# A change to a kernel

A Trainium2 kernel in raw Bass. Each change is traced through the code before it is run; then its result is given, and at the end why.

## The inputs

From the reference program:

~~~python
kernel_name = 'mk_early_fusion_d1_tok_img1024_r4_9099bf'
~~~

The reference program's inputs, by name, type and shape:

~~~text
x: float32 [16, 64, 256, 4]
txt: float32 [16, 32, 256]
L0_tok_Wq_w: float32 [64, 64]
L0_tok_Wq_b: float32 [64]
L0_tok_Wk_w: float32 [64, 64]
L0_tok_Wk_b: float32 [64]
L0_tok_Wv_w: float32 [64, 64]
L0_tok_Wv_b: float32 [64]
L0_tok_w_bias: float32 [256, 256]
L0_tok_out_w: float32 [256, 256]
L0_tok_out_b: float32 [256]
L0_tok_ln_g: float32 [256]
L0_tok_ln_b: float32 [256]
L0_tok_local_mask: bool [256, 256]
L0_attn_Wq: float32 [256, 256]
L0_attn_bq: float32 [256]
L0_attn_Wk: float32 [256, 256]
L0_attn_bk: float32 [256]
L0_attn_Wv: float32 [256, 256]
L0_attn_bv: float32 [256]
L0_attn_Wo: float32 [256, 256]
L0_attn_bo: float32 [256]
L0_ffn_W_exp: float32 [256, 1024]
L0_ffn_b_exp: float32 [1024]
L0_ffn_up_weights: float32 [10, 512, 2, 2]
L0_ffn_up_bias: float32 [1024]
L0_ffn_down_weights: float32 [10, 512, 2, 2]
L0_ffn_W_con: float32 [1024, 256]
L0_ffn_b_con: float32 [256]
L0_ffn_down_bias: float32 [256]
~~~

## The kernel

This version passes the check below. Parts that the changes do not touch are left out, as marked.

~~~python
from contextlib import ExitStack
import concourse.bass as bass
import numpy as np
from concourse import mybir
ALU = mybir.AluOpType
ACT = mybir.ActivationFunctionType
F32 = mybir.dt.float32
F32R = mybir.dt.float32r
BF16 = mybir.dt.bfloat16
U8 = mybir.dt.uint8
U32 = mybir.dt.uint32
AX_X = mybir.AxisListType.X
P = 128
BATCH, C, L, H = 16, 64, 256, 4
LT = 32
S = L + LT
D = C * H
NH, HD = 16, 16
HID = 1024
STAGES = 10
TILES = BATCH * L // P + BATCH * LT // P
IMG_TILES = BATCH * L // P
EPS = 1e-5
MASKED = -1e30
KEEP = 3e38
SLOTS_Q = (0, 0, 0, 1, 1, 2)
SLOTS_K = (0, 1, 2, 0, 1, 0)
SR = HD * len(SLOTS_Q)
NPARTS = 3
M_COLS = 2 * NH + 4
# ... lines 31 to 36 stand in the diff
FF_STEPS = TILES * P // FF_TOK
IN_BLOCK = 7
PATHS = 8 * (2 * P - 2)
def stage_columns(stage, inputs_free):
    n = 2 ** (IN_BLOCK - stage) if inputs_free else 2 ** (stage + 1)
    return 8 * (n - 2), n
class Batch:
    def __init__(self, n, half, parity):
        self.n, self.half, self.parity = n, half, parity
        self.fixed = isinstance(n, int)
class Turn:
    def __init__(self, loop, start, count=BATCH):
        self.loop, self.start, self.count = loop, start, count
    def is_step(self, n):
        return self.loop is None and self.start == n
    def batch(self, lag):
        c = self.start - lag
        if self.loop is None:
            return Batch(c, c // 2, c % 2) if 0 <= c < self.count else None
        return Batch(self.loop * 2 + c, self.loop + c // 2, c % 2)
def run_steps(eng, step, peel, count, lags, first=0):
    for i in range(first, peel):
        step(Turn(None, i, count))
    with eng.Fori(0, (count - peel) // 2) as loop:
        for u in range(2):
            step(Turn(loop, peel + u, count))
    for i in range(count, count + lags):
        step(Turn(None, i, count))
def wait_since(eng, sem, value):
    if isinstance(value, int) and value <= 0:
        return
    eng.wait_ge(sem, value)
def apart(eng, passed):
    eng.sem_inc(passed, 1)
def split_product(pe, out, a, b, start=True, stop=True, check=False):
    pe.matmul(out, a[0], b[0], start=start, stop=False, skip_group_check=check)
    pe.matmul(out, a[0], b[1], start=False, stop=False, skip_group_check=check)
    return pe.matmul(out, a[1], b[0], start=False, stop=stop, skip_group_check=check)
def build(nc, io):
    ctx = ExitStack()
    with ctx:
        def sb(name, shape, dt=F32, where=ctx):
            return where.enter_context(nc.sbuf_tensor(name, shape, dt))
        def sem(name):
            return ctx.enter_context(nc.semaphore(name))
        class K:
            pass
        k = K()
        k.io = io
        k.sem, k.sb = sem, sb
        k.psum = ctx.enter_context(nc.psum_tensor("psum", [P, 8, 512], F32))
        k.passed_sp, k.passed_dve, k.passed_pool = sem("passed_sp"), sem("passed_dve"), sem("passed_pool")
        k.h_all = sb("h_all", [P, TILES, D])
        k.h_ready = sem("h_ready")
        k.h_done = sem("h_done")
        k.stat_txt = sb("stat_txt", [LT, BATCH, 2])
        k.ident = sb("ident", [P, P])
        k.ident_bf = sb("ident_bf", [P, P], BF16)
        k.mask_q = sb("mask_q", [P, 512], BF16)
        k.mask_txt = sb("mask_txt", [P, LT], BF16)
        k.keep_txt = sb("keep_txt", [P, LT])
        k.half_neg = sb("half_neg", [P, 64])
        k.rows = sb("rows", [P, 7, D])
        k.w_att = [sb(f"w_att_{x}", [P, 4, 2, D], F32R) for x in ("hi", "lo")]
        k.b_qk = sb("b_qk", [P, 2, 2])
        with ExitStack() as early:
            k.table = {x: sb(f"table_{x}", [P, HID * D // P], F32, early) for x in ("up", "dn")}
            k.fold_dn = [sb(f"fold_dn_{i}", [P, 8, D], F32, early) for i in range(2)]
        k.w_up = [sb(f"w_up_{x}", [P, 2, 8, P], F32R) for x in ("hi", "lo")]
        k.w_dn = [sb(f"w_dn_{x}", [P, 8, D], F32R) for x in ("hi", "lo")]
        k.b_gelu = sb("b_gelu", [P, 8])
        k.parts_dram = nc.dram_tensor("parts_dram", (2, 2, NPARTS, HD, 8, 2 * S), BF16, kind="Internal").ap()
        k.mrow_dram = nc.dram_tensor("mrow_dram", (2, NPARTS, M_COLS, P), BF16, kind="Internal").ap()
# ... lines 110 to 116 stand in the diff
            k.w_out = [sb(f"w_out_{x}", [P, 2, D], F32R, mixing) for x in ("hi", "lo")]
            mixing_phase = mix_tokens(nc, k, mixing)
            preparing = prepare(nc, k, mixing)
        with ExitStack() as own:
            feeding = feed_forward(nc, k, own)
        with ExitStack() as own:
            attending = attend(nc, k, own)
            run_phases(nc, preparing, mixing_phase, attending, feeding)
def run_phases(nc, *phases):
    with nc.Block() as block:
        @block.sync
        def _(sp):
            for phase in phases:
                phase["sync"](sp)
        @block.scalar
        def _(act):
            for phase in phases:
                phase["scalar"](act)
        @block.vector
        def _(dve):
            for phase in phases:
                phase["vector"](dve)
        @block.tensor
        def _(pe):
            for phase in phases:
                phase["tensor"](pe)
        @block.gpsimd
        def _(pool):
            for phase in phases:
                phase["gpsimd"](pool)
def prepare(nc, k, own):
    sb, sem, io = lambda n, s, d=F32: k.sb(n, s, d, own), k.sem, k.io
    cols = {"up": UP_COLS, "dn": D}
    fold = {"up": [sb(f"fold_up_{i}", [P, 8, UP_COLS]) for i in range(2)], "dn": k.fold_dn}
    table = {x: k.table[x][:, 0:PATHS] for x in cols}
    cross = sb("cross", [P, N_CROSS, UP_COLS])
# ... lines 153 to 158 stand in the diff
    raw_mask = sb("raw_mask", [P, 2, L // 4], U32)
    masked_ew = sb("masked_ew", [P, 2, L])
    raw_bq = sb("raw_bq", [P, 1])
    raw_bqk = sb("raw_bqk", [P, 2, 2])
    up_bias = sb("up_bias", [P, 8])
    txt = sb("txt", [P, 4, D])
    txt_stats = sb("txt_stats", [P, 4, 6])
    txt_mv = sb("txt_mv", [P, 4, 2])
    txt_ve = sb("txt_ve", [P, 4])
    k.txt_rn = sb("txt_rn", [P, 4, 2])
    k.zeroed = sem("raw_zeroed")
    coef_in = sem("coef_in")
    fold_in = {x: sem(f"fold_in_{x}") for x in cols}
    table_in = {x: sem(f"table_in_{x}") for x in cols}
    path_steps = {x: sem(f"path_steps_{x}") for x in cols}
    block_ps = {x: sem(f"block_ps_{x}") for x in cols}
    crossed = sem("crossed")
    folded = sem("folded")
    tok_in, att_in, out_in, ew_in, small_in, txt_in = (
        sem(x) for x in ("tok_in", "att_in", "out_in", "ew_in", "small_in", "txt_in"))
    split_hi, k.split_lo = sem("split_hi"), sem("split_lo")
    mask_steps, tri_copied = sem("mask_steps"), sem("tri_copied")
    ew_masked, small_done = sem("ew_masked"), sem("small_done")
    stats_txt, k.rn_txt, k.stat_moved = sem("stats_txt"), sem("rn_txt"), sem("stat_moved")
    up_turned, up_hi, k.up_lo, dn_hi, k.dn_lo = (
# ... lines 184 to 201 stand in the diff
        sp.dma_start(txt[:], io["txt"].rearrange("(t p) d -> p t d", p=P)).then_inc(txt_in, 16)
# ... lines 203 to 220 stand in the diff
            if n == 5:
                k.mix_first["x_hi"](act)
            if x == "dn" and i == 0:
                act.wait_ge(fold_in[x], 16)
            for f in range(8):
                if i:
                    act.wait_ge(folded, 8 * order[x, i - 1] + (f ^ bit) + 1)
                elif x == "up":
                    act.wait_ge(block_ps["up"], (f ^ bit) + 1)
                wait_since(act, folded, 8 * n + f + 1 - N_CROSS)
                act.activation(cross[:, f % N_CROSS, 0:cols[x]], unit(x, i, f ^ bit), ACT.Copy,
                               scale=coef[x][:, s - IN_BLOCK, f, 1:2]).then_inc(crossed, 1)
        act.wait_ge(ew_masked, 1)
        act.activation(k.ew[:], masked_ew[:], ACT.Exp).then_inc(act_done, 1)
        act.wait_ge(block_ps["dn"], 8)
        act.activation(k.w_dn[0][:].rearrange("p f c -> p (f c)"), k.psum[:, 0:4].rearrange("p b c -> p (b c)"),
                       ACT.Copy).then_inc(dn_hi, 1)
        for a in range(2):
            act.wait_ge(up_turned, a + 1)
            act.activation(k.w_up[0][:, a].rearrange("p c q -> p (c q)"),
                           k.psum[:, 4 + 2 * a:6 + 2 * a].rearrange("p b c -> p (b c)"), ACT.Copy).then_inc(up_hi, 1)
    def vector(dve):
        def multiply_paths(x):
            free_in = x == "dn"
            stages = list(range(IN_BLOCK))[::-1] if free_in else list(range(IN_BLOCK))
            dve.wait_ge(table_in[x], 16)
            at, n = stage_columns(stages[0], free_in)
            for i, s in enumerate(stages[1:]):
                to, m = stage_columns(s, free_in)
                if i:
                    dve.wait_ge(path_steps[x], i)
                before = table[x][:, at:at + 8 * n].rearrange("p (f n) -> p f n", f=8)
                if free_in:
                    before, split = before.unsqueeze(3).broadcast_to([P, 8, n, 2]), "p (f n b) -> p f n b"
                else:
                    before, split = before.unsqueeze(2).broadcast_to([P, 8, 2, n]), "p (f b n) -> p f b n"
                dve.tensor_tensor(table[x][:, to:to + 8 * m].rearrange(split, f=8, b=2), before,
                                  table[x][:, to:to + 8 * m].rearrange(split, f=8, b=2), ALU.mult).then_inc(path_steps[x], 1)
                at, n = to, m
        dve.memset(raw_tok[:], 0.0).then_inc(k.zeroed, 1)
# ... lines 261 to 269 stand in the diff
            if n == 4:
                multiply_paths("dn")
            if n == 5:
                dve.wait_ge(txt_in, 16)
                for t in range(4):
                    dve.bn_stats(txt_stats[:, t], txt[:, t]).then_inc(stats_txt, 1)
                dve.wait_ge(stats_txt, 4)
                for t in range(4):
                    dve.bn_aggr(txt_mv[:, t], txt_stats[:, t]).then_inc(stats_txt, 1)
            for f in range(8):
                dve.wait_ge(crossed, 8 * n + (f | 1 if (x, i) == ("up", 0) else f) + 1)
                if i:
                    dve.wait_ge(folded, 8 * order[x, i - 1] + f + 1)
                elif x == "up":
                    dve.wait_ge(block_ps["up"], f + 1)
                dve.scalar_tensor_tensor(
                    out=fold[x][(i + 1) % 2][:, f, :], in0=unit(x, i, f), scalar=coef[x][:, s - IN_BLOCK, f, 0:1],
                    in1=cross[:, f % N_CROSS, 0:cols[x]], op0=ALU.mult, op1=ALU.add).then_inc(folded, 1)
        dve.wait_ge(small_in, 48)
        dve.wait_ge(folded, 8 * (order["up", LAST] + 1))
        dve.tensor_tensor(k.b_gelu[:], fold["up"][(LAST + 1) % 2][:, :, D], up_bias[:], ALU.add).then_inc(k.dn_lo, 1)
        dve.wait_ge(dn_hi, 1)
        dve.tensor_tensor(k.w_dn[1][:].rearrange("p f c -> p (f c)"), k.psum[:, 0:4].rearrange("p b c -> p (b c)"),
                          k.w_dn[0][:].bitcast(F32).rearrange("p f c -> p (f c)"), ALU.subtract).then_inc(k.dn_lo, 1)
        for a in range(2):
            dve.wait_ge(up_hi, a + 1)
            flat = lambda w: w[:, a].rearrange("p c q -> p (c q)")
            dve.tensor_tensor(flat(k.w_up[1]), k.psum[:, 4 + 2 * a:6 + 2 * a].rearrange("p b c -> p (b c)"),
                              flat(k.w_up[0]).bitcast(F32), ALU.subtract).then_inc(k.up_lo, 1)
    def tensor(pe):
        def through_block(x, f):
            at, n = stage_columns(IN_BLOCK - 1 if x == "up" else 0, x == "dn")
            out = k.psum[:, f, 0:UP_COLS] if x == "up" else k.psum[:, f // 2, D * (f % 2):D * (f % 2) + D]
            pe.matmul(out, table[x][:, at + n * f:at + n * (f + 1)], fold[x][0 if x == "up" else (LAST + 1) % 2][:, f, :],
                      start=True, stop=True).then_inc(block_ps[x], 1)
        pe.wait_ge(path_steps["up"], IN_BLOCK - 1)
        pe.wait_ge(fold_in["up"], 16)
        for f in range(8):
            through_block("up", f)
        pe.wait_ge(path_steps["dn"], IN_BLOCK - 1)
        pe.wait_ge(folded, 8 * (order["dn", LAST] + 1))
        for f in range(8):
            through_block("dn", f)
        pe.wait_ge(folded, 8 * (order["up", LAST] + 1))
        pe.wait_ge(mask_steps, 2)
        for a in range(2):
            for f in range(8):
                last = pe.transpose(k.psum[:, 4 + 2 * a + f // 4, P * (f % 4):P * (f % 4) + P],
                                    fold["up"][(LAST + 1) % 2][:, f, P * a:P * a + P], k.ident[:])
            last.then_inc(up_turned, 1)
    def gpsimd(pool):
        pool.memset(k.ident[:], 1.0).then_inc(mask_steps, 1)
        pool.wait_ge(mask_steps, 1)
        pool.affine_select(out=k.ident[:], in_=k.ident[:], compare_op=ALU.is_equal, fill=0.0, base=0,
                           pattern=[[-1, P]], channel_multiplier=1).then_inc(mask_steps, 1)
        pool.memset(k.mask_q[:], 0.0)
        pool.memset(k.keep_txt[:], KEEP).then_inc(mask_steps, 1)
        pool.wait_ge(mask_steps, 3)
        pool.tensor_scalar(k.ident_bf[:], k.ident[:], 1.0, 0.0, ALU.mult, ALU.add).then_inc(mask_steps, 1)
        pool.affine_select(out=k.mask_q[:].rearrange("p (r k) -> p r k", r=4),
                           in_=k.mask_q[:].rearrange("p (r k) -> p r k", r=4), compare_op=ALU.is_ge,
                           fill=MASKED, base=0, pattern=[[0, 4], [-1, P]], channel_multiplier=1).then_inc(mask_steps, 1)
        for j in range(4):
            pool.wait_ge(mask_steps, 5 + j)
            pool.affine_select(out=k.keep_txt[LT * j:LT * j + LT], in_=k.keep_txt[LT * j:LT * j + LT],
                               compare_op=ALU.is_ge, fill=0.0, base=0, pattern=[[1, LT]],
                               channel_multiplier=-1).then_inc(mask_steps, 1)
        pool.wait_ge(mask_steps, 9)
        pool.memset(k.mask_txt[:], 0.0).then_inc(tri_copied, 1)
        for j in range(4):
            pool.wait_ge(tri_copied, 1 + j)
# ... lines 341 to 355 stand in the diff
        k.mix_first["x_lo"](pool)
        pool.wait_ge(stats_txt, 8)
        pool.wait_ge(k.zeroed, 3)
        pool.tensor_scalar(txt_ve[:], txt_mv[:, :, 1], 1.0, EPS, ALU.mult, ALU.add).then_inc(small_done, 1)
        pool.tensor_scalar(k.txt_rn[:, :, 1], txt_mv[:, :, 0], -1.0, 0.0, ALU.mult, ALU.add).then_inc(small_done, 1)
        pool.wait_ge(small_done, 2)
        pool.tensor_tensor(k.txt_rn[:, :, 0], txt_ve[:], k.half_neg[:, 0:4], ALU.pow).then_inc(k.rn_txt, 1)
        pool.wait_ge(k.rn_txt, 1)
        pool.tensor_tensor(k.txt_rn[:, :, 1], k.txt_rn[:, :, 1], k.txt_rn[:, :, 0], ALU.mult).then_inc(k.rn_txt, 1)
        pool.wait_ge(small_in, 48)
        pool.tensor_scalar(k.b_qk[:, 0], raw_bqk[:, 0], HD ** -0.5, 0.0, ALU.mult, ALU.add)
        pool.tensor_scalar(k.b_qk[:, 1], raw_bqk[:, 1], 1.0, 0.0, ALU.mult, ALU.add).then_inc(small_done, 1)
        pool.tensor_tensor(k.rows[:, 5], k.rows[:, 5], k.rows[:, 6], ALU.add).then_inc(small_done, 1)
        pool.wait_ge(att_in, 64)
        for w in range(4):
            split(k.w_att[0][:, w], k.w_att[1][:, w], raw_att[:, w], 4 + w)
    return {"sync": sync, "scalar": scalar, "vector": vector, "tensor": tensor, "gpsimd": gpsimd}
OUT_B, LN_G, LN_B, ATT_BV, ATT_BO, FF_B = range(6)
def mix_tokens(nc, k, own):
    sb, sem, io = lambda n, s, d=F32: k.sb(n, s, d, own), k.sem, k.io
    x_raw = sb("x_raw", [P, 2, 2, L])
    x_hi = sb("x_hi", [P, 2, 2, L], F32R)
    x_lo = sb("x_lo", [P, 2, 2, L], F32R)
    xt_raw = sb("xt_raw", [P, 2, 2, D])
    xtb = sb("xtb", [P, 2, D])
    ek = sb("ek", [P, 2, 2, D])
    ekv = sb("ekv", [P, 2, 2, D])
    eq = sb("eq", [P, 512])
    den = sb("den", [P, 512])
    rec = sb("rec", [P, 512])
    y = sb("y", [P, 2, L])
    y_hi = sb("y_hi", [P, 2, L], F32R)
    y_lo = sb("y_lo", [P, 2, L], F32R)
    h1 = sb("h1", [P, 2, D])
    st1 = sb("st1", [P, 2, 6])
    mv1 = sb("mv1", [P, 2, 2])
    ve1 = sb("ve1", [P, 2])
    rn1 = sb("rn1", [P, 2, 2])
    z = sb("z", [P, 2, D])
    zg = sb("zg", [P, 2, D])
    x_loaded = [sem(f"x_loaded{i}") for i in range(2)]
    xt_loaded = [sem(f"xt_loaded{i}") for i in range(2)]
    names = ("x_hi_ready x_lo_ready q_ps kv_ps ek_ready nd_ps den_ready rec_ready "
             "y_hi_ready y_lo_ready out_ps xtb_ready st1_ready mv1_ready ve1_ready rstd1_ready rn1_ready "
             "z_ready zg_ready").split()
    s = {n: sem("mix_" + n) for n in names}
    k.ekv_ready, k.eq_ready, k.y_ready, k.h1_ready = (sem("mix_" + n) for n in ("ekv_ready", "eq_ready", "y_ready", "h1_ready"))
    QB, KVB, OUTB = 0, 1, 5
    NUMB, DENB = (3, 6), (4, 7)
    bank = lambda i: k.psum[:, i]
    def row(i):
        return k.rows[:, i].unsqueeze(1).broadcast_to([P, 2, D])
    def round_x(act, b):
        act.wait_ge(x_loaded[b.parity], (b.half + 1) * 16)
        wait_since(act, s["q_ps"], b.n - 1)
        act.activation(x_hi[:, b.parity], x_raw[:, b.parity], ACT.Copy).then_inc(s["x_hi_ready"], 1)
    def rest_x(pool, b):
        pool.wait_ge(s["x_hi_ready"], b.n + 1)
        wait_since(pool, s["q_ps"], b.n - 1)
        pool.tensor_tensor(x_lo[:, b.parity], x_raw[:, b.parity], x_hi[:, b.parity].bitcast(F32),
                           ALU.subtract).then_inc(s["x_lo_ready"], 1)
    def starts(b):
        return b and b.fixed and b.n == 0
    first = Batch(0, 0, 0)
    k.mix_first = {"x_hi": lambda act: round_x(act, first), "x_lo": lambda pool: rest_x(pool, first)}
    def sync(sp):
        def step(turn):
            if b := turn.batch(0):
                wait_since(sp, s["x_lo_ready"], b.n - 1)
                apart(sp, k.passed_sp)
                sp.dma_start(x_raw[:, b.parity].rearrange("p a l -> p (a l)"), io["x"][b.n] if b.fixed else
                             io["x"][bass.ds(b.n, 1)].rearrange("o p c -> (o p) c")).then_inc(x_loaded[b.parity], 16)
            if b := turn.batch(3):
                wait_since(sp, s["xtb_ready"], b.n - 1)
                apart(sp, k.passed_sp)
                src = io["xt"][bass.ds(b.n, 1)].rearrange("o (t p) d -> p (o t) d", p=P)
                sp.dma_start(xt_raw[:, b.parity], src).then_inc(xt_loaded[b.parity], 16)
        run_steps(sp, step, 6, BATCH, 3)
    def scalar(act):
        act.wait_ge(k.split_lo, 3)
        def step(turn):
# ... lines 437 to 448 left out
            if b := turn.batch(1):
                act.wait_ge(s["kv_ps"], b.n + 1)
                wait_since(act, s["nd_ps"], b.n - 1)
                act.activation(ek[:, b.parity].rearrange("p t (a c) -> p t a c", a=2),
                               k.psum[:, KVB:KVB + 2].rearrange("p t (a v c) -> p t a v c", a=2, v=2)[:, :, :, 0],
                               ACT.Exp).then_inc(s["ek_ready"], 1)
            if b := turn.batch(2):
                act.wait_ge(s["q_ps"], b.n + 1)
                wait_since(act, s["den_ready"], b.n)
                act.activation(eq[:], bank(QB), ACT.Exp, bias=k.nb_q[:], scale=-1.0).then_inc(k.eq_ready, 1)
# ... lines 459 to 463 left out
    def vector(dve):
        def step(turn):
            if turn.is_step(BATCH):
                k.attend_first["stats"](dve)
            if turn.is_step(BATCH + 4):
                k.attend_first["rest_xt"](dve)
            if b := turn.batch(3):
                dve.wait_ge(k.eq_ready, b.n + 1)
                dve.wait_ge(s["nd_ps"], b.n + 1)
                wait_since(dve, s["rec_ready"], b.n)
                dve.scalar_tensor_tensor(out=den[:], in0=eq[:], scalar=1.0, in1=bank(DENB[b.parity]),
                                         op0=ALU.add, op1=ALU.mult).then_inc(s["den_ready"], 1)
                dve.wait_ge(s["den_ready"], b.n + 1)
                wait_since(dve, k.y_ready, b.n)
                dve.reciprocal(rec[:], den[:]).then_inc(s["rec_ready"], 1)
                dve.wait_ge(s["rec_ready"], b.n + 1)
                wait_since(dve, s["y_lo_ready"], b.n)
                dve.tensor_tensor(y[:].rearrange("p a l -> p (a l)"), bank(NUMB[b.parity]), rec[:],
                                  ALU.mult).then_inc(k.y_ready, 1)
            if b := turn.batch(4):
                dve.wait_ge(s["out_ps"], b.n + 1)
                dve.wait_ge(s["xtb_ready"], b.n + 1)
                wait_since(dve, s["z_ready"], b.n)
                dve.tensor_tensor(h1[:].rearrange("p t d -> p (t d)"), bank(OUTB),
                                  xtb[:].rearrange("p t d -> p (t d)"), ALU.add).then_inc(k.h1_ready, 1)
                dve.wait_ge(k.h1_ready, b.n + 1)
                wait_since(dve, s["mv1_ready"], b.n * 2)
                for t in range(2):
                    dve.bn_stats(st1[:, t], h1[:, t]).then_inc(s["st1_ready"], 1)
                dve.wait_ge(s["st1_ready"], b.n * 2 + 2)
                wait_since(dve, s["rn1_ready"], b.n)
                apart(dve, k.passed_dve)
                for t in range(2):
                    dve.bn_aggr(mv1[:, t], st1[:, t]).then_inc(s["mv1_ready"], 1)
            if b := turn.batch(1):
                dve.wait_ge(s["ek_ready"], b.n + 1)
                dve.tensor_tensor(ekv[:, b.parity].rearrange("p t (a c) -> p t a c", a=2),
                                  k.psum[:, KVB:KVB + 2].rearrange("p t (a v c) -> p t a v c", a=2, v=2)[:, :, :, 1],
                                  ek[:, b.parity].rearrange("p t (a c) -> p t a c", a=2),
                                  ALU.mult).then_inc(k.ekv_ready, 1)
        run_steps(dve, step, 6, BATCH, 5)
    def tensor(pe):
        pe.wait_ge(k.split_lo, 3)
        pe.wait_ge(k.zeroed, 3)
        pe.wait_ge(k.dn_lo, 2)
        def step(turn):
            if b := turn.batch(4):
                pe.wait_ge(s["y_hi_ready"], b.n + 1)
                pe.wait_ge(s["y_lo_ready"], b.n + 1)
                wait_since(pe, k.h1_ready, b.n)
                for t in range(2):
                    for a in range(2):
                        last = split_product(pe, k.psum[:, OUTB, D * t:D * t + D],
                                             [v[:, a, P * t:P * t + P] for v in (y_hi, y_lo)],
                                             [w[:, a] for w in k.w_out], start=a == 0, stop=a == 1)
                last.then_inc(s["out_ps"], 1)
            if b := turn.batch(2):
                wait_since(pe, k.eq_ready, b.n)
                x = (x_hi[:, b.parity], x_lo[:, b.parity])
                for a in range(2):
                    last = split_product(pe, k.psum[:, QB, L * a:L * a + L], [w[:, 0] for w in k.w_tok],
                                         [v[:, a] for v in x])
                last.then_inc(s["q_ps"], 1)
            if b := turn.batch(1):
                pe.wait_ge(s["x_hi_ready"], b.n + 1)
                pe.wait_ge(s["x_lo_ready"], b.n + 1)
# ... lines 530 to 537 stand in the diff
                                             [w[:, 1:3].rearrange("p v c -> p (v c)") for w in k.w_tok],
                                             start=False, stop=a == 1)
                last.then_inc(s["kv_ps"], 1)
            if b := turn.batch(2):
                pe.wait_ge(k.ekv_ready, b.n + 1)
                wait_since(pe, k.y_ready, b.n - 1)
                for src, out in ((ek, DENB[b.parity]), (ekv, NUMB[b.parity])):
                    for a in range(2):
                        for t in range(2):
                            last = pe.matmul(k.psum[:, out, L * a:L * a + L], src[:, b.parity, t, P * a:P * a + P],
                                             k.ew[:, t], start=t == 0, stop=t == 1)
                last.then_inc(s["nd_ps"], 1)
        run_steps(pe, step, 6, BATCH, 4)
    def gpsimd(pool):
        def step(turn):
            if turn.is_step(BATCH + 1):
                k.attend_first["moments"](pool)
            if b := turn.batch(4):
                pool.wait_ge(xt_loaded[b.parity], (b.half + 1) * 16)
                wait_since(pool, k.h1_ready, b.n)
                pool.tensor_tensor(xtb[:], xt_raw[:, b.parity], row(OUT_B), ALU.add).then_inc(s["xtb_ready"], 1)
            if b := turn.batch(5):
                pool.wait_ge(s["z_ready"], b.n + 1)
                wait_since(pool, k.h_ready, b.n)
                pool.tensor_tensor(zg[:], z[:], row(LN_G), ALU.mult).then_inc(s["zg_ready"], 1)
                pool.wait_ge(s["zg_ready"], b.n + 1)
                pool.tensor_tensor(k.h_all[:, bass.ds(b.n * 2, 2), :], zg[:], row(LN_B),
                                   ALU.add).then_inc(k.h_ready, 1)
            if (b := turn.batch(0)) and not starts(b):
                rest_x(pool, b)
            if b := turn.batch(3):
                pool.wait_ge(s["y_hi_ready"], b.n + 1)
                wait_since(pool, s["out_ps"], b.n)
                pool.tensor_tensor(y_lo[:], y[:], y_hi[:].bitcast(F32), ALU.subtract).then_inc(s["y_lo_ready"], 1)
            if b := turn.batch(4):
                pool.wait_ge(s["mv1_ready"], b.n * 2 + 2)
                wait_since(pool, s["z_ready"], b.n)
                apart(pool, k.passed_pool)
                pool.tensor_scalar(ve1[:], mv1[:, :, 1], 1.0, EPS, ALU.mult, ALU.add).then_inc(s["ve1_ready"], 1)
                pool.tensor_scalar(rn1[:, :, 1], mv1[:, :, 0], -1.0, 0.0, ALU.mult, ALU.add)
                pool.wait_ge(s["ve1_ready"], b.n + 1)
                pool.tensor_tensor(rn1[:, :, 0], ve1[:], k.half_neg[:, 0:2], ALU.pow).then_inc(s["rstd1_ready"], 1)
                pool.wait_ge(s["rstd1_ready"], b.n + 1)
                pool.tensor_tensor(rn1[:, :, 1], rn1[:, :, 1], rn1[:, :, 0], ALU.mult).then_inc(s["rn1_ready"], 1)
        run_steps(pool, step, 6, BATCH, 5)
    return {"sync": sync, "scalar": scalar, "vector": vector, "tensor": tensor, "gpsimd": gpsimd}
def attend(nc, k, own):
    sb, sem, io = lambda n, s, d=F32: k.sb(n, s, d, own), k.sem, k.io
    head = [(i % 2) * 8 + i // 2 for i in range(NH)]
    q_st = [sb(f"q_st{i}", [SR + NPARTS, NH, S], BF16) for i in range(2)]
    k_st = [sb(f"k_st{i}", [SR + NPARTS, NH, S], BF16) for i in range(2)]
    qk = sb("qk", [P, 2, 2, S])
    qk_rest = sb("qk_rest", [P, 2, 2, S])
    parts = sb("parts", [P, NPARTS, 2, 2 * S], BF16)
    prob = sb("prob", [P, HSLOTS, W_KT1 + S])
    txt_in = sb("txt_in", [LT, D])
    txt_res = sb("txt_res", [LT, D])
    xn = sb("xn", [P, 3, D])
    xt_hi = [sb(f"xt_hi{i}", [P, 2, S], F32R) for i in range(2)]
    xt_lo = [sb(f"xt_lo{i}", [P, 2, S], F32R) for i in range(2)]
    xt_txt4 = [[sb(f"xt_txt4_{x}{i}", [P, 2, 4, LT], F32R) for x in ("hi", "lo")] for i in range(2)]
    v_aug = [sb(f"v_aug{i}", [P, 3, NH, 2 * HD]) for i in range(2)]
    prob_txt = sb("prob_txt", [P, GROUPS, LT])
# ... lines 601 to 616 left out
    names = ("txt_loaded res_loaded xn_ready xnT_ps xnT_hi xnT_lo q_ps k_ps v_ps qk_ready part_h rest_h part_m rest_m "
# ... lines 618 to 620 left out
             "h_txt_stored ones_set st_ready mv_ready ve_ready rstd_ready rn_ready").split()
# ... lines 622 to 627 left out
    bank = lambda i: k.psum[:, i]
# ... lines 629 to 639 left out
    def moments(pool, b):
# ... lines 641 to 647 left out
        pool.tensor_tensor(out[:, :, 0], ve[:], k.half_neg[:, 0:2], ALU.pow).then_inc(s["rstd_ready"], 1)
        pool.wait_ge(s["rstd_ready"], b.n + 1)
        pool.tensor_tensor(out[:, :, 1], out[:, :, 1], out[:, :, 0], ALU.mult).then_inc(s["rn_ready"], 1)
    def normalise(act, b):
        if starts(b):
            act.wait_ge(k.stat_moved, 64)
            act.wait_ge(k.split_lo, 7)
# ... lines 655 to 666 left out
    def rest_xt(dve, b):
        dve.wait_ge(s["xnT_hi"], b.n + 1)
        wait_since(dve, s["v_ps"], b.n - 1)
        hi, lo = xt_hi[b.parity], xt_lo[b.parity]
        dve.tensor_tensor(lo[:], k.psum[:, 0:2, 0:S], hi[:].bitcast(F32), ALU.subtract).then_inc(s["xnT_lo"], 1)
        dve.wait_ge(s["xnT_lo"], b.n * 3 + 1)
        for dst, src in zip(xt_txt4[b.parity], (hi, lo)):
# ... lines 674 to 682 left out
    def sync(sp):
# ... lines 684 to 687 left out
        def step(turn):
            if b := turn.batch(0):
# ... lines 690 to 693 left out
                sp.dma_start(txt_in[:], io["txt"][bass.ds(b.n * LT, LT), :]).then_inc(s["txt_loaded"], 16)
            if b := turn.batch(4):
# ... lines 696 to 699 left out
                sp.dma_start(txt_res[:], io["txt"][bass.ds(b.n * LT, LT), :]).then_inc(s["res_loaded"], 16)
# ... lines 701 to 710 left out
            if b := turn.batch(1):
# ... lines 712 to 723 left out
                for first, n in ((0, 3), (3, 2), (5, 1)):
                    to = slice(HD * first, HD * (first + n))
# ... lines 726 to 736 left out
    def scalar(act):
        def leave_qk(b):
            for x, base, ps, scale in ((0, 0, "q_ps", HD ** -0.5), (1, 4, "k_ps", 1.0)):
# ... lines 740 to 744 left out
                for a in range(2):
                    last = act.activation(qk[:, x, a], k.psum[:, base + a, 0:S], ACT.Identity,
                                          bias=k.b_qk[:, x, a:a + 1], scale=scale)
# ... lines 748 to 759 left out
        def exps(b, g):
            if g == 0:
                act.wait_ge(s["stt_ps"], b.n + 1)
                wait_since(act, s["ctx_ps"], b.n * GROUPS)
                act.activation(prob_txt[:].rearrange("p g q -> p (g q)"), k.psum[:, 7, 0:GROUPS * LT],
                               ACT.Exp).then_inc(s["expt_done"], 1)
            wait_since(act, s["ctx_ps"], b.n * GROUPS + (g - 1))
            for j in range(4):
                i = 4 * g + j
                act.wait_ge(s["st_ps"], b.n * NH + (i + 1))
                act.activation(prob[:, i % HSLOTS], k.psum[:, SCORE_BANKS[i % 3], 0:W_KT1 + S], ACT.Exp).then_inc(s["exp_done"], 1)
# ... lines 771 to 798 left out
    def vector(dve):
# ... lines 800 to 819 left out
        def rest_ct(b):
            dve.wait_ge(s["ctxT_hi"], b.n + 1)
            wait_since(dve, s["o_ps"], b.n)
            dve.tensor_tensor(ct_lo[:], k.psum[:, 2:4, 0:S], ct_hi[:].bitcast(F32), ALU.subtract).then_inc(s["ctxT_lo"], 1)
        def leave_v(b):
# ... lines 825 to 827 left out
            bias = k.rows[:, ATT_BV].rearrange("p (h c) -> p h c", h=NH)
# ... lines 829 to 832 left out
        def split3(b, half):
            flat = lambda t: t[:].rearrange("p x a q -> p (x a q)")
            part = lambda i: parts[:, i].rearrange("p x q -> p (x q)")
            if half == 0:
                dve.wait_ge(s["part_h"], b.n + 1)
                wait_since(dve, s["parts_ready"], b.n)
                dve.tensor_tensor(flat(qk_rest), flat(qk), part(0), ALU.subtract).then_inc(s["rest_h"], 1)
            else:
# ... lines 841 to 843 left out
                dve.tensor_tensor(part(2), flat(qk_rest), part(1), ALU.subtract).then_inc(s["parts_ready"], 1)
# ... lines 845 to 863 left out
        def split_maxima(b):
# ... lines 865 to 869 left out
            dve.tensor_tensor(nmax_rest[:], nmax[:], mparts[:, 0], ALU.subtract).then_inc(s["mr_h"], 1)
# ... lines 871 to 873 left out
            dve.tensor_tensor(mparts[:, 2], nmax_rest[:], mparts[:, 1], ALU.subtract).then_inc(s["mp_ready"], 1)
# ... lines 875 to 908 left out
    def tensor(pe):
        pe.wait_ge(k.split_lo, 7)
# ... lines 911 to 974 left out
        def scores_for_max(b, g, which):
            q, kk = q_st[b.parity], k_st[b.parity]
            heads = range(4 * g, 4 * g + 4)
            if which == 0:
# ... lines 979 to 982 left out
                pe.matmul(bank(0), k.ident_bf[:], k.mask_q[:], start=True, stop=False, skip_group_check=True)
# ... lines 984 to 1007 left out
        def scores_transposed(b, pair):
            q, kk = q_st[b.parity], k_st[b.parity]
            rows = slice(0, SR + NPARTS)
            if pair == 0:
# ... lines 1012 to 1016 left out
                for h in range(NH):
                    j = h % 4
                    last = pe.matmul(k.psum[LT * j:LT * j + LT, 7, LT * (h // 4):LT * (h // 4) + LT],
                                     kk[rows, h, L:S], q[rows, h, L:S], start=True, stop=True)
                last.then_inc(s["stt_ps"], 1)
            for h in (2 * pair, 2 * pair + 1):
# ... lines 1023 to 1027 left out
                pe.matmul(out[:, 0:W_KT1], kk[rows, h, P:L], q[rows, h, P:S], start=True, stop=True)
                pe.matmul(out[:, W_KT1:W_KT1 + S], kk[rows, h, 0:P], q[rows, h, 0:S], start=True,
# ... lines 1030 to 1086 left out
    def gpsimd(pool):
# ... lines 1088 to 1095 left out
        def step(turn):
            if b := turn.batch(4):
                pool.wait_ge(s["res_loaded"], b.n * 16 + 16)
                wait_since(pool, k.h_done, b.n)
                pool.tensor_tensor(hb[:], k.h_all[:, bass.ds(b.n * 2, 2), :],
                                   k.rows[:, ATT_BO].unsqueeze(1).broadcast_to([P, 2, D]), ALU.add)
                pool.tensor_tensor(hb_txt[:], txt_res[:], k.rows[0:LT, ATT_BO], ALU.add).then_inc(s["hb_ready"], 1)
# ... lines 1103 to 1125 left out
ORDER = "s0 m0 s1 m1 m2 s2 m3 s3 v0 m4 m5 s4 m6 s5 v1 m7 s6 m8 s7 m9 v2 m10 m11 v3".split()
STATS_AT, NORMALISE_AT, TURN_AT = 1, 3, 5
def feed_forward(nc, k, own):
    sb, sem, io = lambda n, s, d=F32: k.sb(n, s, d, own), k.sem, k.io
# ... lines 1130 to 1135 left out
    xt = [[sb(f"ff_xt_{x}{i}", [P, 2, FF_TOK], F32R) for x in ("hi", "lo")] for i in range(2)]
# ... lines 1137 to 1141 left out
    names = ("txt_in st_ready mv_ready ve_ready rstd_ready rn_ready xn_ready xnT_ps xnT_hi xnT_lo u_ps g_ready g_hi g_lo "
             "y_ps hb_ready out_ready").split()
# ... lines 1144 to 1157 left out
    def rest_xt(dve, b):
        for a in range(2):
            dve.wait_ge(s["xnT_hi"], b.n * 2 + (a + 1))
            wait_since(dve, s["u_ps"], (b.n - 1) * 8)
            dve.tensor_tensor(xt[b.parity][1][:, a], k.psum[:, XT[a]], xt[b.parity][0][:, a].bitcast(F32),
                              ALU.subtract).then_inc(s["xnT_lo"], 1)
# ... lines 1164 to 1182 left out
    def moments(pool, b):
# ... lines 1184 to 1189 left out
        pool.tensor_tensor(rn[:, :, 0], ve[:], k.half_neg[:, 0:T], ALU.pow).then_inc(s["rstd_ready"], 1)
# ... lines 1191 to 1195 left out
        pool.tensor_tensor(hb[:, b.parity], k.h_all[:, bass.ds(b.n * T, T), :],
                           k.rows[:, FF_B].unsqueeze(1).broadcast_to([P, T, D]), ALU.add).then_inc(s["hb_ready"], 1)
    def sync(sp):
        sp.dma_start(k.h_all[:, IMG_TILES:], k.h_txt_dram.rearrange("(t p) d -> p t d", p=P)).then_inc(s["txt_in"], 16)
        def step(turn):
            if b := turn.batch(1):
                sp.wait_ge(s["out_ready"], b.n + 1)
                u = b.parity
                if b.fixed and b.n == FF_STEPS - 1:
                    for t in range(T):
                        for j in range(4):
                            sp.dma_start(io["out"][4 * t + j, L:S], out[LT * j:LT * j + LT, u, t]).then_inc(stored[u], 16)
                else:
                    apart(sp, k.passed_sp)
                    for j in range(2):
                        dst = io["out"][bass.ds(b.n * 2 + j, 1), 0:L].rearrange("o (t p) d -> p (o t) d", p=P)
                        sp.dma_start(dst, out[:, u, 2 * j:2 * j + 2]).then_inc(stored[u], 16)
        run_steps(sp, step, 5, FF_STEPS, 1, first=1)
# ... lines 1214 to 1228 left out
    def vector(dve):
# ... lines 1230 to 1240 left out
        def step(turn):
            next_b, b, last_b = turn.batch(0), turn.batch(1), turn.batch(2)
            for c in range(8):
                if b:
# ... lines 1245 to 1248 left out
                    dve.tensor_tensor(g_lo[:, c % 2], g[:, c % 2], g_hi[:, c % 2].bitcast(F32), ALU.subtract).then_inc(s["g_lo"], 1)
# ... lines 1250 to 1256 left out
    def tensor(pe):
# ... lines 1258 to 1269 left out
        def up(b, c):
# ... lines 1271 to 1276 left out
        def step(turn):
# ... lines 1278 to 1280 left out
            for c in range(8):
                if b:
                    up(b, c)
# ... lines 1284 to 1303 left out
def block_coefficients(weights, transposed):
    unit = np.arange(8)[None, :] * P + np.arange(P)[:, None]
    out = np.empty((P, STAGES - IN_BLOCK, 8, 2), weights.dtype)
    for s in range(IN_BLOCK, STAGES):
        other = unit ^ (1 << s)
        out[:, s - IN_BLOCK, :, 0] = stage_weight(weights, s, unit, unit)
        out[:, s - IN_BLOCK, :, 1] = stage_weight(weights, s, other, unit) if transposed else stage_weight(weights, s, unit, other)
    return out
def path_table(weights, inputs_free):
    out = np.empty((P, PATHS), weights.dtype)
    p, f = np.arange(P)[:, None, None], np.arange(8)[None, :, None] * P
    for s in range(IN_BLOCK):
        at, n = stage_columns(s, inputs_free)
        free = np.arange(n)[None, None, :]
        low = (1 << s) - 1
        output, inp = (p, free << s) if inputs_free else (free, p)
        before = f + ((inp & ~low) | (output & low))
        after = (before & ~(1 << s)) | (output & (1 << s))
        out[:, at:at + 8 * n] = stage_weight(weights, s, after, before).reshape(P, 8 * n)
    return out
def kernel(x, txt, L0_tok_Wq_w, L0_tok_Wq_b, L0_tok_Wk_w, L0_tok_Wk_b, L0_tok_Wv_w, L0_tok_Wv_b, L0_tok_w_bias,
# ... lines 1325 to 1331 left out
    arrays = {
        "x": x.reshape(BATCH, C, L, 2, 2).transpose(0, 4, 1, 3, 2).reshape(BATCH, P, 2 * L),
        "xt": x.transpose(0, 2, 3, 1).reshape(BATCH, L, D),
        "txt": a(txt).reshape(BATCH * LT, D),
        "w_tok": np.stack([a(w).T for w in (L0_tok_Wq_w, L0_tok_Wk_w, L0_tok_Wv_w)]),
        "b_tok_rows": np.stack([np.tile(a(b), 4) for b in (L0_tok_Wq_b, L0_tok_Wk_b, L0_tok_Wv_b)]),
        "b_tok_q": np.tile(a(L0_tok_Wq_b), 2).reshape(P, 1),
        "ew": a(L0_tok_w_bias).T,
        "mask": np.ascontiguousarray(a(L0_tok_local_mask).T).view(np.uint32),
        "w_out": a(L0_tok_out_w),
        "rows": np.stack([a(v) for v in (L0_tok_out_b, L0_tok_ln_g, L0_tok_ln_b, L0_attn_bv, L0_attn_bo, L0_ffn_b_con,
                                         L0_ffn_down_bias)]),
        "w_att": np.stack([a(v) for v in (L0_attn_Wq, L0_attn_Wk, L0_attn_Wv, L0_attn_Wo)]),
        "b_qk": np.stack([a(v).reshape(2, P) for v in (L0_attn_bq, L0_attn_bk)]).transpose(2, 0, 1),
# ... lines 1346 to 1349 left out
        "table_up": path_table(a(L0_ffn_up_weights), False),
        "table_dn": path_table(a(L0_ffn_down_weights), True),
        "up_bias": a(L0_ffn_up_bias).reshape(8, P).T,
    }
    nc = bacc.Bacc("TRN2", target_bir_lowering=False, num_devices=1)
    io, feeds = {}, {}
    for name, v in arrays.items():
        v = np.ascontiguousarray(v)
        feeds[f"in_{name}"] = v
        io[name] = nc.dram_tensor(f"in_{name}", v.shape, mybir.dt.from_np(v.dtype), kind="ExternalInput").ap()
    io["out"] = nc.dram_tensor("out_h", (BATCH, S, D), F32, kind="ExternalOutput").ap()
    build(nc, io)
    return run_bass_kernel_spmd(nc, [feeds], core_ids=[0]).results[0]["out_h"]
~~~

## The check

Each version is built for the chip and then run in the instruction-level simulator with its race detector on. The run must end, and the outputs must be finite and agree with the reference within bounds. A version can fail by a data race, a semaphore race, a deadlock, NaN or inf, wrong values, a read of memory that it has not written, or a refusal by the build. The simulator fills memory that was never written with NaN and refuses most reads of bytes that still belong to an earlier tile. The race detector takes semaphore waits and drains, with what follows from them, as order. Queue order serves between TensorE's matmuls and transposes, except in the row-tile case below; on another engine it does not order a compute instruction's write after an earlier compute instruction's read, whatever the distance. It also counts as data races, when nothing orders them, two engines on one PSUM bank and 32-partition quadrant, reads included; two matmuls from different row tiles of one tiling mode into one bank and quadrant; and two Pool instructions in which different Q7 cores both read or both write the same 16 partitions, the cores being counted from each operand's start partition. A wait on an engine's compute instruction covers its earlier compute instructions. Most reads of SBUF or PSUM bytes last written under another tensor's name are refused, padding included.

## Change 1, to the kernel above

~~~diff
--- before.py
+++ after.py
@@ -31,6 +31,7 @@
 GROUPS = 4
 W_KT1 = S - P
 UP_COLS = D + 1
+LOW_ROW = 32
 N_CROSS = 4
 HSLOTS = 8
 FF_TOK = 512
@@ -110,7 +111,7 @@
         k.h_txt_dram = nc.dram_tensor("h_txt_dram", (BATCH * LT, D), F32, kind="Internal").ap()
         with ExitStack() as mixing:
             k.w_tok = [sb(f"w_tok_{x}", [P, 3, P], F32R, mixing) for x in ("hi", "lo")]
-            k.b_kv = [sb(f"b_kv_{x}", [P, 512], F32R, mixing) for x in ("hi", "lo")]
+            k.b_kv = sb("b_kv", [P, 512], F32R, mixing)
             k.ones = sb("ones", [P, P], F32R, mixing)
             k.nb_q = sb("nb_q", [P, 1], F32, mixing)
             k.ew = sb("ew", [P, 2, L], F32, mixing)
@@ -153,6 +154,7 @@
     coef = {x: sb(f"coef_{x}", [P, STAGES - IN_BLOCK, 8, 2]) for x in cols}
     raw_tok = sb("raw_tok", [P, 3, P])
     raw_kv = sb("raw_kv", [P, 512])
+    warm = sb("warm", [P, 1])
     raw_att = sb("raw_att", [P, 4, 2, D])
     raw_out = sb("raw_out", [P, 2, D])
     raw_ew = sb("raw_ew", [P, 2, L])
@@ -184,18 +186,31 @@
         sem(x) for x in ("up_turned", "up_hi", "up_lo", "dn_hi", "dn_lo"))
     act_done = sem("prep_act_done")
     steps = []
-    for i in range(STAGES - IN_BLOCK):
-        steps += [("dn", i, STAGES - 1 - i), ("up", i, IN_BLOCK + i)]
+    for x, i in (("dn", 0), ("dn", 1), ("up", 0), ("dn", 2), ("up", 1), ("up", 2)):
+        steps.append((x, i, STAGES - 1 - i if x == "dn" else IN_BLOCK + i))
     order = {(x, i): n for n, (x, i, _) in enumerate(steps)}
     LAST = STAGES - IN_BLOCK - 1
     def unit(x, i, f):
         return k.psum[:, f, 0:UP_COLS] if x == "up" and i == 0 else fold[x][i % 2][:, f, :]
     def sync(sp):
-        sp.dma_start(table["up"][:], io["table_up"]).then_inc(table_in["up"], 16)
         for x in ("dn", "up"):
             sp.dma_start(coef[x][:], io[f"coef_{x}"]).then_inc(coef_in, 16)
         sp.dma_start(fold["dn"][0][:], io["w_con"].rearrange("(f p) c -> p f c", p=P)).then_inc(fold_in["dn"], 16)
+        sp.dma_start(table["up"][:], io["table_up"]).then_inc(table_in["up"], 16)
         sp.dma_start(fold["up"][0][:], io["w_exp"].rearrange("(f p) c -> p f c", p=P)).then_inc(fold_in["up"], 16)
+        sp.wait_ge(k.zeroed, 2)
+        for j in range(2):
+            for w in range(3):
+                sp.dma_start(raw_tok[C * j:C * j + C, w, C * j:C * j + C], io["w_tok"][w]).then_inc(tok_in, 16)
+        for r in (0, LOW_ROW):
+            for v in range(2):
+                sp.dma_start(raw_kv[r:r + 1, :].rearrange("o (a v b c) -> o v a b c", a=2, v=2, b=2)[:, v].rearrange("o a b c -> o a (b c)"),
+                             io["b_tok_rows"][1 + v:2 + v]).then_inc(tok_in, 16)
+        sp.dma_start(raw_bq[:], io["b_tok_q"]).then_inc(tok_in, 16)
+        sp.dma_start(raw_ew[:], io["ew"].rearrange("(t p) q -> p t q", p=P)).then_inc(ew_in, 16)
+        sp.dma_start(raw_mask[:], io["mask"].rearrange("(t p) q -> p t q", p=P)).then_inc(ew_in, 16)
+        sp.dma_start(raw_bqk[:], io["b_qk"]).then_inc(small_in, 16)
+        sp.dma_start(up_bias[:], io["up_bias"]).then_inc(small_in, 16)
         sp.dma_start(table["dn"][:], io["table_dn"]).then_inc(table_in["dn"], 16)
         sp.dma_start(k.rows[:], io["rows"].partition_broadcast(P)).then_inc(small_in, 16)
         sp.dma_start(raw_out[:], io["w_out"].rearrange("(a p) n -> p a n", p=P)).then_inc(out_in, 16)
@@ -203,18 +218,8 @@
         for w in range(4):
             sp.dma_start(raw_att[:, w], io["w_att"][w].rearrange("(a p) n -> p a n", p=P)).then_inc(att_in, 16)
     def scalar(act):
-        act.wait_ge(k.zeroed, 2)
-        for j in range(2):
-            for w in range(3):
-                act.dma_start(raw_tok[C * j:C * j + C, w, C * j:C * j + C], io["w_tok"][w]).then_inc(tok_in, 16)
-        for v in range(2):
-            act.dma_start(raw_kv[0:1, :].rearrange("o (a v b c) -> o v a b c", a=2, v=2, b=2)[:, v].rearrange("o a b c -> o a (b c)"),
-                          io["b_tok_rows"][1 + v:2 + v]).then_inc(tok_in, 16)
-        act.dma_start(raw_bq[:], io["b_tok_q"]).then_inc(tok_in, 16)
-        act.dma_start(raw_ew[:], io["ew"].rearrange("(t p) q -> p t q", p=P)).then_inc(ew_in, 16)
-        act.dma_start(raw_mask[:], io["mask"].rearrange("(t p) q -> p t q", p=P)).then_inc(ew_in, 16)
-        act.dma_start(raw_bqk[:], io["b_qk"]).then_inc(small_in, 16)
-        act.dma_start(up_bias[:], io["up_bias"]).then_inc(small_in, 16)
+        act.wait_ge(k.zeroed, 3)
+        act.activation(warm[:], k.half_neg[:, 0:1], ACT.Exp)
         act.wait_ge(coef_in, 32)
         for n, (x, i, s) in enumerate(steps):
             bit = 1 << (s - IN_BLOCK)
@@ -261,9 +266,10 @@
         dve.memset(raw_kv[:], 0.0).then_inc(k.zeroed, 1)
         dve.memset(k.ones[:].bitcast(F32), 1.0)
         dve.memset(k.half_neg[:], -0.5).then_inc(k.zeroed, 1)
-        multiply_paths("up")
         dve.wait_ge(coef_in, 32)
         for n, (x, i, s) in enumerate(steps):
+            if n == 1:
+                multiply_paths("up")
             if n == 3:
                 dve.wait_ge(ew_in, 32)
                 dve.tensor_tensor(masked_ew[:], raw_ew[:], raw_mask[:].bitcast(U8), ALU.mult).then_inc(ew_masked, 1)
@@ -341,15 +347,17 @@
             pool.affine_select(out=k.mask_txt[LT * j:LT * j + LT], in_=k.mask_txt[LT * j:LT * j + LT],
                                compare_op=ALU.is_ge, fill=MASKED, base=0, pattern=[[-1, LT]],
                                channel_multiplier=1).then_inc(tri_copied, 1)
-        def split(hi, lo, raw, n):
+        def split(hi, lo, raw, n, rows=slice(0, P)):
             pool.tensor_scalar(hi, raw, 1.0, 0.0, ALU.mult, ALU.add).then_inc(split_hi, 1)
             pool.wait_ge(split_hi, n)
-            pool.tensor_tensor(lo, raw, hi.bitcast(F32), ALU.subtract).then_inc(k.split_lo, 1)
+            pool.tensor_tensor(lo, raw[rows], hi[rows].bitcast(F32), ALU.subtract).then_inc(k.split_lo, 1)
         pool.wait_ge(tri_copied, 5)
         pool.wait_ge(k.zeroed, 2)
-        pool.wait_ge(tok_in, 16 * 9)
+        pool.wait_ge(tok_in, 16 * 11)
         split(k.w_tok[0][:], k.w_tok[1][:], raw_tok[:], 1)
-        split(k.b_kv[0][:], k.b_kv[1][:], raw_kv[:], 2)
+        low = slice(LOW_ROW, 2 * LOW_ROW)
+        split(k.b_kv[:], k.b_kv[low], raw_kv[:], 2, low)
+        pool.wait_ge(k.split_lo, 2)
         pool.tensor_scalar(k.nb_q[:], raw_bq[:], -1.0, 0.0, ALU.mult, ALU.add)
         pool.wait_ge(out_in, 16)
         split(k.w_out[0][:], k.w_out[1][:], raw_out[:], 3)
@@ -530,8 +538,7 @@
                 wait_since(pe, k.ekv_ready, b.n)
                 x = (x_hi[:, b.parity], x_lo[:, b.parity])
                 for t in range(2):
-                    pe.matmul(bank(KVB + t), k.ones[:], k.b_kv[0][:], start=True, stop=False)
-                    pe.matmul(bank(KVB + t), k.ones[:], k.b_kv[1][:], start=False, stop=False)
+                    pe.matmul(bank(KVB + t), k.ones[:], k.b_kv[:], start=True, stop=False)
                     for a in range(2):
                         last = split_product(pe, k.psum[:, KVB + t, 2 * P * a:2 * P * a + 2 * P],
                                              [v[:, a, P * t:P * t + P] for v in x],
~~~

### Trace

**1. The hunks, in order.**
- `LOW_ROW = 32` is new.
- `k.b_kv` becomes one `[P, 512]` F32R tensor instead of a hi/lo pair.
- `warm` `[P, 1]` is new.
- `steps` is reordered to dn0, dn1, up0, dn2, up1, up2. This touches `order`, `crossed`, `folded`, `cross` and PSUM banks 0-7.
- Sync: `table["up"]` loads later. The small loads move from ACT to SP behind `k.zeroed >= 2`. `raw_kv` is loaded on rows 0 and 32.
- Scalar: the DMAs and their wait go. A wait `k.zeroed >= 3` and an Exp into `warm` are added.
- Vector: `multiply_paths("up")` moves to `n == 1`.
- Pool: `split` gains `rows`, `tok_in` is awaited at 176, the `b_kv` low part goes in place on rows 32:64, and a wait `k.split_lo >= 2` is added.
- PE mix: one bias matmul per bank instead of two.

**2. DMA counts.** `tok_in` gets 6 (w_tok) + 4 (two rows, two v) + 1 (`raw_bq`) = 11 DMAs, so 176, and the Pool waits for `16 * 11`. `ew_in` gets 2 DMAs (32), `small_in` gets `raw_bqk`, `up_bias` and `rows` (48), `coef_in` 32. Every wait is on the full total, so no partial count can meet it. The writes into `raw_tok` and `raw_kv` follow `sp.wait_ge(k.zeroed, 2)`, which is the two zeroing memsets. Those memsets open the DVE stream with no wait before them, so SP cannot stall there.

**3. The warm-up Exp.** It reads `k.half_neg[:, 0:1]` after `k.zeroed >= 3`, the increment on the `half_neg` memset. Nothing reads `warm`, and exp(-0.5) is finite. Could its bytes clash with later phases, whose tensors may reuse the freed region? It is ACT's first instruction, and every later ACT increment (`crossed` onward) covers it. The removed wait on `zeroed >= 2` is subsumed.

**4. New order, data dependences.** The map is dn0=0, dn1=1, up0=2, dn2=3, up1=4, up2=5, with stages s = 9, 8, 7, 7, 8, 9 and bits 4, 2, 1, 1, 2, 4.
- n=0: ACT waits `fold_in["dn"]`. f=0..3 run freely, and f=4 waits `folded >= 1` for the reuse of slot 0. DVE waits `crossed >= f+1`, which also carries the `fold_in` order.
- n=1, dn1, now directly after dn0: ACT waits `folded >= (f^2)+1`, so f=0 needs 3 and f=5 needs 8. The slot wait is `8+f+1-4`, so f=0 needs 5 and f=3 needs 8. All of these come from step 0, or from DVE items at least four behind.
- n=3: ACT waits `8 + (f^1) + 1`.
- n=4: ACT waits `16 + (f^2) + 1`.
- n=5, directly after up1: ACT waits `32 + (f^4) + 1`. f=3 needs 40, and the slot wait for f=7 needs 44, with DVE f=3 needing `crossed >= 44`. No cycle forms.

**5. Does DVE overwrite a fold buffer that is still being read?** In step i, DVE writes `fold[x][(i+1)%2][:, f]`, which step i-1 read.
- dn1 writes `fold_dn[0][f]` after `crossed >= 8+f+1`. That covers all eight ACT reads of step 0. `folded >= f+1` covers DVE's own read.
- dn2 writes `fold_dn[1][f]` after `crossed >= 25+f` and `folded >= 9+f`, which closes both readers.
- up1 writes `fold_up[0][f]`, read by the PE block matmul f. `folded >= 17+f` follows the DVE op that waited `block_ps["up"] >= f+1`.
- up2 writes `fold_up[1][f]` after `crossed >= 41+f` and `folded >= 33+f`.

**6. PSUM banks at n=2 (up0).** ACT item f reads bank `f^1`, DVE item f reads bank f. The Trainium skill, "PSUM — Partial Sum Buffer", counts two engines reading one bank and quadrant as a collision. DVE waits `crossed >= 16 + (f|1) + 1`: f=0 and f=1 both need 18, after ACT has read banks 1 and 0, and f=6, 7 need 24. ACT never returns to those banks in that step. Both wait `block_ps["up"]` for their bank first.

PE then overwrites banks 0-3 after `folded >= 8*(3+1) = 32`, past all up0 reads (done by 24). The transposes into banks 4-7 wait `folded >= 48`. No bank is shared unordered.

**7. Deadlock through the moved `multiply_paths("up")`?** DVE finishes step 0, waits `table_in["up"]`, then raises `path_steps["up"]` to 6. PE needs only that and `fold_in["up"]`. ACT first needs `block_ps["up"]` at n=2, after the n==1 call. The hooks keep their indices: `masked_ew` at n=3, `multiply_paths("dn")` at n=4 (needed by PE after `folded >= 32`), `x_hi` and the text statistics at n=5. ACT's `x_hi` waits `x_loaded[0]`, issued by SP after the prepare loads, and SP's only prepare wait was cleared in step 2. `k.table` shares bytes with `w_up`. ACT writes its hi half after `block_ps["dn"] >= 8` and `up_turned`, and DVE its lo half after `up_hi`, which follow every table use on PE and DVE.

**8. The in-place split.** The first op writes `b_kv[:]` = rounded `raw_kv` on 128 partitions and raises `split_hi` to 2. After `pool.wait_ge(split_hi, 2)`, `tensor_tensor(b_kv[32:64], raw_kv[32:64], b_kv[32:64].bitcast(F32), subtract)` runs. Output and both inputs start at partition 32, and the in-place access is elementwise on identical addresses. Row 0 holds hi(b), row 32 holds b - hi(b), and the other rows hold 0. `ones` times `b_kv` sums the rows to b, as the two matmuls did. `start=True` still clears the bank on the first matmul, and the split products add onto bits it set. PE waits `k.split_lo >= 3` before reading. The `split_lo` count stays 3, then 7.

**9. Q7 cores counted from the start partition.** The operand at 32:64 uses cores 0-1 for partitions that cores 2-3 serve in full-width instructions. The Trainium skill, "GPSIMD Engine Reference", states that consecutive Pool instructions are no barrier between cores. So every full-width Pool instruction near it must be ordered.
- Before: the last earlier Pool instruction is the `b_kv` hi op. The wait `split_hi >= 2` covers it and all earlier ones, including the `w_tok` low op and the mask selects.
- After: the `nb_q` op reads and writes all partitions with cores 2-3 on 32:64. The new `pool.wait_ge(k.split_lo, 2)` stands between them, and value 2 is reached only by the in-place op, since only the Pool increments `split_lo`.

The other splits pass `raw[0:128]` and `hi[0:128]`, the same operands as before.

**10. Space.** One 2 KiB tensor per partition goes and `warm` is added, so the mixing scope shrinks.

**11. Weighing.** No count, cycle, bank or value fault was found. The riskiest new access is the in-place Pool op on partitions 32:64. It is closed before by `pool.wait_ge(split_hi, n)` and after by `pool.wait_ge(k.split_lo, 2)`. Next come the back-to-back steps dn0/dn1 and up1/up2, closed by the `order`-based `folded` waits. The forecast is a pass.

Verdict before the run: it passes the check (chance of passing: 85 in 100).

### Result

The version passed the check.

## Why change 1 passed

A near version failed with a data race:

~~~text
RaceCondition: Serialization hazard (Pool instruction with Q7 core 0 reading SBUF partitions 32-47 then Pool instruction with Q7 core 2 reading SBUF partitions 32-47): the earlier instruction is Pool instruction #24 and engine Pool is only synchronized with Pool instructions through #23 when the current instruction issues; two Q7 cores both reading, or both writing, the same 16 SBUF partitions at the same time can corrupt data and hang the Pool engine (seen on trn2 hardware). Make the Pool engine wait for the earlier instruction's completion before it issues the current one.
Earlier instruction:
[cut]
~~~

From that version to this one:

~~~diff
--- before.py
+++ after.py
@@ -358,4 +358,5 @@
         low = slice(LOW_ROW, 2 * LOW_ROW)
         split(k.b_kv[:], k.b_kv[low], raw_kv[:], 2, low)
+        pool.wait_ge(k.split_lo, 2)
         pool.tensor_scalar(k.nb_q[:], raw_bq[:], -1.0, 0.0, ALU.mult, ALU.add)
         pool.wait_ge(out_in, 16)
~~~

The weakest place was the new in-place low split on the Pool engine, `split(k.b_kv[:], k.b_kv[low], raw_kv[:], 2, low)` with `low = slice(32, 64)`. The check's rule counts Q7 cores from each operand's start partition and flags two unordered Pool instructions in which different cores both read, or both write, the same 16 partitions. The subtract starts at partition 32, so core 0 reads partitions 32-47. In a full-width instruction core 2 reads them.

`pool.wait_ge(split_hi, n)` with n = 2 orders it after the full-width hi op. The next instruction, `pool.tensor_scalar(k.nb_q[:], raw_bq[:], ...)`, is full-width, and `pool.wait_ge(k.split_lo, 2)` holds it until the subtract completes, since that subtract is the second increment of `split_lo`.

The near version lacks exactly that wait. Its message names core 0 and then core 2 reading partitions 32-47, with Pool synchronized through #23 but not #24. The message names no tensors; #24 is likely the subtract, #23 the hi op, and the current instruction the `nb_q` op.

The Trainium skill, "GPSIMD Engine Reference", says consecutive Pool instructions are no barrier between cores. The message reports corruption and hangs on trn2. The chip was not run.

The trace in hindsight. Step 9 decided it: it counted cores from partition 32 and named both waits, and the near version's message confirms that `pool.wait_ge(k.split_lo, 2)` is the needed one. The counts recompute: `tok_in` 6 + 4 + 1 = 11 DMAs, 176; `folded` 32 and 48 for PE; `crossed` 18 and 24 at up0. Step 3 rested partly on left-out lines of later phases, and step 10 formed no space total; the pass settles both for the build and the simulator. It likewise settles that the in-place subtract on rows 32:64 builds and that one bias matmul gives values within bounds.

To carry over. When a change adds a Pool instruction whose operands start at a partition other than 0, count its Q7 cores from that start and check for a completion wait both before it and before the next Pool instruction that spans the same partitions, even when the two share no tensor.
